# A change to a kernel

A Trainium2 kernel in raw Bass. Each change is traced through the code before it is run; then its result is given, and at the end why.

## The inputs

From the reference program:

~~~python
kernel_name = 'mk_audio_tower_d1_tok_aud1d768_r4_e2d1c7'
~~~

The reference program's inputs, by name, type and shape:

~~~text
x: float32 [64, 20000]
L0_tok_mel_filters: float32 [40, 51]
L0_tok_dct: float32 [13, 40]
L0_tok_w_proj: float32 [13, 192]
L0_tok_b_proj: float32 [192]
L0_attn_Wq: float32 [192, 192]
L0_attn_Wk: float32 [192, 192]
L0_attn_Wv: float32 [192, 192]
L0_attn_Wo: float32 [192, 192]
L0_attn_proj: float32 [64, 16]
L0_ffn_Wqk: float32 [192, 384]
L0_ffn_bqk: float32 [384]
L0_ffn_Wv: float32 [3, 192, 64]
L0_ffn_bv: float32 [3, 64]
L0_ffn_conv_w: float32 [64, 1, 3]
L0_ffn_conv_b: float32 [64]
L0_ffn_glob: float32 [4, 64]
L0_ffn_pos_bias: float32 [64, 64]
L0_ffn_Wg1: float32 [192, 32]
L0_ffn_bg1: float32 [32]
L0_ffn_Wg2: float32 [32, 3]
L0_ffn_bg2: float32 [3]
L0_ffn_Wp: float32 [192, 192]
L0_ffn_bp: float32 [192]
~~~

## The kernel

This version passes the check below. Parts that the changes do not touch are left out, as marked.

~~~python
import itertools
import concourse.bass as bass
from concourse import mybir
from contextlib import ExitStack
BATCH, AUDIO = 64, 20000
FRAME, STEP = 100, 160
S = 1 + (AUDIO - FRAME) // STEP
NFFT = FRAME // 2 + 1
NPOW = FRAME
NMEL, NMFCC, DIM = 40, 13, 192
NY = NMFCC + 1
NL = 3 * NMEL
KP = NL + 2
HW = DIM + NY
HEADS, DH, M = 12, 16, 64
HH = HEADS // 2
# ... lines 17 to 19 left out
SP = S + 1
KT = DIM // 2
G = 4
NG = BATCH // G
LN_EPS = 1e-5
LOG_EPS = 1e-6
LN_1E4 = 9.210340371976184
NEG = -1e30
PAIRS = [(0, 0), (0, 1), (0, 2), (1, 0), (1, 1), (2, 0)]
KY = len(PAIRS) * NY
KB = 3 * HEADS
KZ = KY + KB
ZW = 2 * KZ
def audio_tower(nc, ins, out):
    fp32, bf16, f32r = mybir.dt.float32, mybir.dt.bfloat16, mybir.dt.float32r
    ALU, ACT, AX = mybir.AluOpType, mybir.ActivationFunctionType, mybir.AxisListType.X
    ctx = ExitStack()
    def sb(name, shape, dt=fp32):
        return ctx.enter_context(nc.sbuf_tensor(name, shape, dt))
    def sem(name):
        return ctx.enter_context(nc.semaphore(name))
    with ctx:
        dft = sb("dft", [FRAME, NPOW])
        ident = sb("ident", [128, 128])
        identb = sb("identb", [128, 128], bf16)
        causalb = sb("causalb", [S, NE, S], bf16)
        ones = sb("ones", [128, 128])
        onesb = sb("onesb", [128, 128], bf16)
        bd = sb("bd", [128, 2])
        log_eps = sb("log_eps", [128, 1])
        neg_half = sb("neg_half", [128, G])
        mel2 = sb("mel2", [NPOW, NL])
        pd = sb("pd", [KP, HW])
        pdh = sb("pdh", [KP, HW], f32r)
        pdr = sb("pdr", [KP, HW], f32r)
        less_e = sb("less_e", [KP, 2])
        w_raw = sb("w_raw", [KY, 2 * DIM], bf16)
        w_q0 = sb("w_q0", [KY, HEADS * M], bf16)
        w_qe = sb("w_qe", [KZ, HEADS * M], bf16)
        w_ke = sb("w_ke", [KZ, HEADS * M], bf16)
        w_vo = sb("w_vo", [HH * NY, 2, DIM])
        f_w = sb("f_w", [128, 2, FW])
        f_bvg = sb("f_bvg", [3, DIM + NH])
        f_wh = sb("f_wh", [128, 2, FW], f32r)
        f_wl = sb("f_wl", [128, 2, FW], f32r)
        f_bqk = sb("f_bqk", [128, 3])
        f_bparts = sb("f_bparts", [3, DIM + NH], bf16)
        f_wp = sb("f_wp", [KT + 1, 2, DIM])
        f_wg2 = sb("f_wg2", [S, NE, NH + 1])
        less_b = sb("less_b", [3, 2])
        f_cw = sb("f_cw", [HD, 3])
        f_cb = sb("f_cb", [HD, 1])
        h_all = sb("h_all", [S, BATCH, HW])
        zt_all = sb("zt_all", [S, BATCH, ZW], bf16)
        ysT_all = sb("ysT_all", [KY, BATCH, S], bf16)
        y_all = sb("y_all", [S, BATCH, NY])
        yk_all = sb("yk_all", [S, BATCH, 3, NY + 1], bf16)
        own = ExitStack()
        def tmp(name, shape, dt=fp32):
            return own.enter_context(nc.sbuf_tensor(name, shape, dt))
        heads = tmp("heads", [KB, HEADS * M])
        headsb = tmp("headsb", [KB, HEADS * M], bf16)
        less_q = tmp("less_q", [KZ, 2])
        less_k = tmp("less_k", [KZ, 2])
        blk = tmp("blk", [KT, HH * NY])
        causal = tmp("causal", [S, S])
        dctx = tmp("dctx", [NY, KP])
        wpb = tmp("wpb", [NY, DIM])
        wpc = tmp("wpc", [NY, DIM])
        wrow = tmp("wrow", [NY, 2])
        wpcT = tmp("wpcT", [KT, 2, NY])
        wpcT6 = tmp("wpcT6", [KT, 2, KY])
        wqk_a = tmp("wqk_a", [KT, 2, 2 * DIM])
        wv_a = tmp("wv_a", [KT, 2, DIM])
        wo_a = tmp("wo_a", [KT, 2, DIM])
        projb = tmp("projb", [KT, HH * M])
        a6 = tmp("a6", [KT, 4, KB + KY + KB])
        avT = tmp("avT", [KT, 2, HH * NY])
        part = [[tmp(f"part{p}{i}", [KZ, HH * M], bf16) for i in range(2)] for p in range(2)]
        rest = [tmp(f"rest{i}", [KZ, HH * M]) for i in range(2)]
        bank = [ctx.enter_context(nc.psum_tensor(f"bank{i}", [128, 512], fp32)) for i in range(8)]
        w_in = sem("w_in")
        s_pe, s_act, s_dve, s_pool = sem("s_pe"), sem("s_act"), sem("s_dve"), sem("s_pool")
        first = [
            (wpb[:, :], ins["wpb"]), (dctx[:, :], ins["dctx"]), (ident[:, :], ins["ident"]),
            (wqk_a[:, :, 0:DIM], ins["wq"].rearrange("(t p) n -> p t n", t=2)),
            (wqk_a[:, :, DIM:2 * DIM], ins["wk"].rearrange("(t p) n -> p t n", t=2)),
            (wv_a[:, :, :], ins["wv"].rearrange("(t p) n -> p t n", t=2)),
            (blk[:, :], ins["blk"]), (projb[:, :], ins["projb"]),
            (wo_a[:, :, :], ins["wo"].rearrange("(t p) n -> p t n", t=2)),
            (less_q[:, :], ins["less_q"]), (less_k[:, :], ins["less_k"]), (heads[:, :], ins["heads"]),
        ]
        later = [
            (dft[:, :], ins["dft"]), (mel2[:, :], ins["mel2"]), (pd[:, DIM:HW], ins["dctxT"]), (less_e[:, :], ins["less_e"]),
            (bd[:, :], ins["bd"]), (causal[:, :], ins["causal"]),
            (f_w[:, 0, :], ins["f_w"][0:128, :]), (f_w[0:64, 1, :], ins["f_w"][128:DIM, :]),
            (f_w[64:128, 1, :], ins["f_w"][128:DIM, :]), (f_bqk[:, :], ins["f_bqk"]),
            (f_bvg[:, :], ins["f_bvg"].broadcast_to([3, DIM + NH])),
            (f_wp[0:KT, :, :], ins["f_wp"].rearrange("(t p) n -> p t n", t=2)),
            (f_wp[KT:KT + 1, 1, :], ins["f_bp"]),
            (f_wg2[:, :, :].rearrange("p e n -> p (e n)"), ins["f_wg2"].broadcast_to([S, NE * (NH + 1)])),
            (less_b[:, :], ins["less_b"]), (f_cw[:, :], ins["f_cw"]), (f_cb[:, :], ins["f_cb"]),
        ]
        loads = first + later
        def rep(x, lo, n):
            return a6[:, x, lo:lo + n]
        chunks = [(w_raw, slice(0, 2 * DIM), KY, less_k, [(wpcT6[:, t, :], wqk_a[:, t, :]) for t in range(2)])]
        for half in range(2):
            cols = slice(half * HH * M, (half + 1) * HH * M)
            chunks.append((w_q0, cols, KY, less_k, [(rep(half, KB, KY), projb[:, :])]))
            chunks.append((w_ke, cols, KY, less_k, [(rep(2 + half, KB, KY), projb[:, :])]))
            chunks.append((w_qe, cols, KZ, less_q, [(rep(half, 0, KZ), projb[:, :])]))
        NC = len(chunks)
        c_pe, c_p0, c_x1, c_p1, c_x2 = sem("c_pe"), sem("c_p0"), sem("c_x1"), sem("c_p1"), sem("c_x2")
        heads_b, heads_in = sem("heads_b"), sem("heads_in")
        w_later = sem("w_later")
        def issue(eng, half):
            for n, (dst, src) in enumerate(loads):
                if n % 2 == half:
                    eng.dma_start(dst, src).then_inc(w_in if n < len(first) else w_later, 16)
        with nc.Block() as block:
            @block.sync
            def _(sp):
                issue(sp, 0)
                sp.wait_ge(heads_b, 1)
# ... lines 145 to 151 stand in the diff
                for n in range(NC + 1):
                    if n < NC:
                        rows = chunks[n][2]
                        act.wait_ge(c_pe, n + 1)
                        if n >= 2:
                            act.wait_ge(c_x1, n - 1)
                        nc.scalar.activation(part[0][n % 2][0:rows, :], bank[4 + n % 4][0:rows, 0:HH * M], ACT.Copy)\
                            .then_inc(c_p0, 1)
                    if n > 0:
                        c = n - 1
                        rows = chunks[c][2]
                        act.wait_ge(c_x1, c + 1)
                        if c >= 2:
                            act.wait_ge(c_x2, c - 1)
                        nc.scalar.activation(part[1][c % 2][0:rows, :], rest[c % 2][0:rows, :], ACT.Copy).then_inc(c_p1, 1)
            @block.gpsimd
            def _(pool):
                nc.gpsimd.memset(a6[:, :, :], 0.0).then_inc(s_pool, 1)
                nc.gpsimd.memset(yk_all[:, :, :, :], 0.0).then_inc(s_pool, 1)
                pool.wait_ge(s_pool, 2)
                nc.gpsimd.memset(yk_all[:, :, 0, NY:NY + 1], 1.0)
                nc.gpsimd.memset(onesb[:, :], 1.0)
                nc.gpsimd.memset(ones[:, :], 1.0)
                nc.gpsimd.memset(log_eps[:, :], LOG_EPS)
                nc.gpsimd.memset(neg_half[:, :], -0.5)
                pool.wait_ge(w_in, 16 * len(first))
                nc.gpsimd.tensor_copy(headsb[:, :], heads[:, :]).then_inc(heads_b, 1)
            @block.tensor
            def _(pe):
                pe.wait_ge(w_in, 16 * len(first))
                nc.tensor.matmul(bank[0][0:KP, 0:DIM], dctx[:, :], wpb[:, :], start=True, stop=True)\
                    .then_inc(s_pe, 1)
# ... lines 184 to 201 left out
                for n, (dst, cols, rows, later_rows, terms) in enumerate(chunks):
                    if n >= 4:
                        pe.wait_ge(c_x1, n - 3)
                    for t, (l, r) in enumerate(terms):
                        last = nc.tensor.matmul(bank[4 + n % 4][0:rows, 0:HH * M], l, r, start=(t == 0),
# ... lines 207 to 209 left out
            def _(dve):
# ... lines 211 to 213 left out
                link(nc.vector.tensor_scalar(wrow[:, 1:2], wrow[:, 0:1], 1.0 / DIM, None, ALU.mult))
                link(nc.vector.tensor_scalar(wpc[:, :], wpb[:, :], wrow[:, 1:2], None, ALU.subtract))
# ... lines 216 to 220 left out
                for t in range(2):
                    link(nc.vector.tensor_copy(
                        wpcT6[:, t, :].rearrange("p (r n) -> p r n", n=NY),
                        wpcT[:, t:t + 1, :].broadcast_to([KT, len(PAIRS), NY])))
# ... lines 225 to 227 left out
                for n in range(4):
                    src = bank[2][0:KT, n * NY:(n + 1) * NY].rearrange("p (r n) -> p r n", r=1)
                    link(nc.vector.tensor_scalar(
                        a6[:, n, KB:KB + KY].rearrange("p (r n) -> p r n", n=NY),
                        src.broadcast_to([KT, len(PAIRS), NY]), 0.5, None, ALU.mult))
                for n in range(2):
                    src = bank[2][0:KT, (4 + n) * NY:(5 + n) * NY].rearrange("p (r n) -> p r n", r=1)
                    link(nc.vector.tensor_tensor(
                        avT[:, n, :].rearrange("p (r n) -> p r n", n=NY),
                        src.broadcast_to([KT, HH, NY]), blk[:, :].rearrange("p (r n) -> p r n", n=NY), ALU.mult))
# ... lines 238 to 241 left out
                for n in range(NC + 1):
                    if n < NC:
# ... lines 244 to 247 left out
                        nc.vector.scalar_tensor_tensor(rest[n % 2][0:rows, :], part[0][n % 2][0:rows, :], later_rows[0:rows, 0:1],
                                                       bank[4 + n % 4][0:rows, 0:HH * M], ALU.mult, ALU.add).then_inc(c_x1, 1)
                    if n > 0:
                        dst, cols, rows, later_rows, _ = chunks[n - 1]
                        dve.wait_ge(c_p1, n)
                        nc.vector.scalar_tensor_tensor(dst[0:rows, cols], part[1][(n - 1) % 2][0:rows, :], later_rows[0:rows, 1:2],
                                                       rest[(n - 1) % 2][0:rows, :], ALU.mult, ALU.add).then_inc(c_x2, 1)
                dve.wait_ge(w_later, 16 * len(later))
                link(nc.vector.tensor_copy(pdh[:, :], pd[:, :]))
                nc.vector.scalar_tensor_tensor(pdr[:, :], pdh[:, :], less_e[:, 1:2], pd[:, :], ALU.mult, ALU.add)
                nc.vector.tensor_copy(identb[:, :], ident[:, :])
                nc.vector.tensor_copy(causalb[:, :, :],
                                      causal[:, :].rearrange("p (e s) -> p e s", e=1).broadcast_to([S, NE, S]))
# ... lines 261 to 276 left out
        for j in range(unroll):
            step(i * unroll + j, j, i)
    for t in range(items, items + skew):
        step(t, t % unroll, t // unroll)
def there(t, items):
    return not isinstance(t, int) or 0 <= t < items
def wait(eng, s, n):
    if not isinstance(n, int) or n > 0:
        eng.wait_ge(s, n)
COUNTS = itertools.count()
def wait_apart(eng, s, n, *others):
    if isinstance(n, int):
        for x in (*others, (s, n)):
            wait(eng, *x)
        return
    with eng.register(f"count{next(COUNTS)}") as r:
        eng.reg_add(r, n, 0)
        for x in others:
            wait(eng, *x)
        eng.wait_ge(s, 1)
        eng.wait_ge(s, r)
def with_exitstack_sb(phase):
    def run(nc, sem, *rest):
        with ExitStack() as own:
            phase(nc, lambda name, shape, dt=mybir.dt.float32: own.enter_context(nc.sbuf_tensor(name, shape, dt)),
                  sem, *rest)
    return run
@with_exitstack_sb
def tokens(nc, sb, sem, bank, ins, out, v):
    fp32, bf16, f32r = mybir.dt.float32, mybir.dt.bfloat16, mybir.dt.float32r
    ALU, ACT = mybir.AluOpType, mybir.ActivationFunctionType
    ident, identb, dft, mel2, pdr, less_e, ones = (
# ... lines 309 to 314 stand in the diff
    xT = [sb(f"xT{i}", [FRAME, T]) for i in range(2)]
    power = [sb(f"power{i}", [NPOW, T]) for i in range(2)]
    logE = [sb(f"logE{i}", [NL, G, S]) for i in range(2)]
    logEh = [sb(f"logEh{i}", [NL, G, S], f32r) for i in range(2)]
    logEp = [sb(f"logEp{i}", [KP, G, SP], f32r) for i in range(2)]
    stats = [sb(f"stats{i}", [S, G, 6]) for i in range(2)]
    mv = [sb(f"mv{i}", [S, G, 2]) for i in range(2)]
    vare = [sb(f"vare{i}", [S, G]) for i in range(2)]
    rstd = [sb(f"rstd{i}", [S, G]) for i in range(2)]
    yrest = sb("yrest", [S, G, NY])
    bp0, bp1 = sb("bp0", [3, DIM + NH], bf16), sb("bp1", [3, DIM + NH], bf16)
    brest = sb("brest", [3, DIM + NH])
    x_in = [sem(f"x_in{i}") for i in range(2)]
    p_xT, p_dft, p_mel, p_hy, p_ysT = (sem(n) for n in ("p_xT", "p_dft", "p_mel", "p_hy", "p_ysT"))
    a_xT, a_pow, a_log, a_h = (sem(n) for n in ("a_xT", "a_pow", "a_log", "a_h"))
    d_stat, d_y, d_ysT, d_var, d_aggr, d_log = (sem(n) for n in ("d_stat", "d_y", "d_ysT", "d_var", "d_aggr", "d_log"))
    g_rstd, g_yk = sem("g_rstd"), sem("g_yk")
    B_XT, B_DFT, B_MEL, B_HY, B_YST = bank[0], bank[1], bank[2], bank[3:5], bank[5]
    SKEW = 7
    frames = ins["x"].rearrange("b (f s) -> f b s", s=STEP)
    def gsl(t):
        return bass.ds(t * G, G)
    with nc.Block() as block:
        @block.sync
        def _(sp):
            def step(t, j, i):
                if there(t, NG):
# ... lines 342 to 347 stand in the diff
                if there(t, NG):
                    wait(pe, x_in[j], (t - j) * 8 + 16)
                    wait(pe, a_xT, t)
                    for b in range(G):
                        last = nc.tensor.transpose(B_XT[0:FRAME, b * S:(b + 1) * S], xg[j][:, b, :], ident[0:S, 0:S])
                    last.then_inc(p_xT, 1)
                if there(t - 1, NG):
                    wait(pe, a_xT, t)
                    wait(pe, a_pow, t - 1)
                    nc.tensor.matmul(B_DFT[0:NPOW, 0:T], dft[:, :], xT[1 - j][:, :], start=True, stop=True)\
                        .then_inc(p_dft, 1)
                if there(t - 2, NG):
                    wait(pe, a_pow, t - 1)
                    wait(pe, a_log, t - 2)
                    nc.tensor.matmul(B_MEL[0:NL, 0:T], mel2[:, :], power[j][:, :], start=True, stop=True)\
                        .then_inc(p_mel, 1)
                if there(t - 3, NG):
                    wait(pe, d_log, t - 2)
                    wait(pe, a_h, t - 3)
                    for b in range(G):
                        last = nc.tensor.matmul(B_HY[b // 2][0:S, (b % 2) * HW:(b % 2 + 1) * HW],
                                                logEp[1 - j][:, b, 0:S], pdr[:, :], start=True, stop=True)
                    last.then_inc(p_hy, 1)
                if there(t - 6, NG):
                    wait(pe, d_y, 5 * (t - 5))
                    wait(pe, d_ysT, t - 6)
                    for b in range(G):
                        last = nc.tensor.matmul(B_YST[0:KY, b * S:(b + 1) * S], zt_all[:, (t - 6) * G + b, KB:KB + KY],
                                                identb[0:S, 0:S], start=True, stop=True)
                    last.then_inc(p_ysT, 1)
            pipeline(pe, step, NG, 2, SKEW)
        @block.scalar
        def _(act):
            def step(t, j, i):
                if there(t, NG):
# ... lines 383 to 385 left out
                if there(t - 1, NG):
# ... lines 387 to 389 left out
                if there(t - 2, NG):
                    wait(act, p_mel, t - 1)
                    wait(act, d_log, t - 3)
                    for x in (logE, logEh):
                        last = nc.scalar.activation(x[j][:, :, :], B_MEL[0:NL, 0:T].rearrange("p (b s) -> p b s", b=G), ACT.Ln,
                                                    bias=log_eps[0:NL, :])
                    last.then_inc(a_log, 1)
                if there(t - 3, NG):
                    wait(act, p_hy, t - 2)
                    for half in range(2):
                        last = nc.scalar.activation(
                            h_all[:, bass.ds((t - 3) * G + 2 * half, 2), :],
                            B_HY[half][0:S, 0:2 * HW].rearrange("p (b n) -> p b n", b=2), ACT.Copy)
                    last.then_inc(a_h, 1)
            pipeline(act, step, NG, 2, SKEW)
        @block.gpsimd
        def _(pool):
            def step(t, j, i):
                if there(t - 4, NG):
                    u = j
                    wait_apart(pool, d_var, t - 3)
                    nc.gpsimd.tensor_tensor(rstd[u][:, :], vare[u][:, :], neg_half[0:S, :], ALU.pow).then_inc(g_rstd, 1)
                if there(t - 6, NG):
                    z = zt_all[:, gsl(t - 6), KB:KB + KY].rearrange("p b (r n) -> p b r n", n=NY)
                    wait_apart(pool, d_y, 5 * (t - 5))
                    nc.gpsimd.tensor_copy(yk_all[:, gsl(t - 6), :, 0:NY], z[:, :, 1::2, :]).then_inc(g_yk, 1)
            pipeline(pool, step, NG, 2, SKEW)
        @block.vector
        def _(dve):
            def step(t, j, i):
                u = 1 - j
                if there(t - 3, NG):
                    wait(dve, a_log, t - 2)
# ... lines 423 to 462 stand in the diff
                    logEp[i][:, :, :], ones[0:KP, 0:SP].rearrange("p (b s) -> p b s", b=1).broadcast_to([KP, G, SP])))
            link(nc.vector.tensor_copy(f_wh[:, :, :], f_w[:, :, :]))
            link(nc.vector.tensor_tensor(f_wl[:, :, :], f_w[:, :, :], f_wh[:, :, :], ALU.subtract))
            link(nc.vector.tensor_copy(bp0[:, :], f_bvg[:, :]))
            link(nc.vector.scalar_tensor_tensor(brest[:, :], bp0[:, :], less_b[:, 0:1], f_bvg[:, :], ALU.mult, ALU.add))
            link(nc.vector.tensor_copy(bp1[:, :], brest[:, :]))
            link(nc.vector.scalar_tensor_tensor(f_bparts[:, :], bp1[:, :], less_b[:, 1:2], brest[:, :], ALU.mult, ALU.add))
            pipeline(dve, step, NG, 2, SKEW)
@with_exitstack_sb
def attention(nc, sb, sem, bank, ins, out, v):
    fp32, bf16 = mybir.dt.float32, mybir.dt.bfloat16
    ALU, ACT, AX = mybir.AluOpType, mybir.ActivationFunctionType, mybir.AxisListType.X
    ident, identb, ones = v["ident"], v["identb"], v["ones"]
    w_raw, w_q0, w_qe, w_ke, w_vo = v["w_raw"], v["w_q0"], v["w_qe"], v["w_ke"], v["w_vo"]
    h_all, zt_all, ysT_all, yk_all, onesb, bd = (v[n] for n in ("h_all", "zt_all", "ysT_all", "yk_all", "onesb", "bd"))
    f16 = mybir.dt.float16
    HALF = HH * M
    R1 = NY + 1
    mx_all = sb("mx_all", [S, BATCH, 2 * HEADS])
    dg_all = sb("dg_all", [S, BATCH, 2 * HEADS])
    mxk = sb("mxk", [S, G * HEADS])
    stab = sb("stab", [G * HEADS, 1])
    stabd = sb("stabd", [G * HEADS, G * HEADS])
    off0 = sb("off0", [S, G, 2 * HEADS])
    off = sb("off", [S, G, 2, HEADS])
    orest = sb("orest", [S, G, 2, HEADS])
    sq = [sb(f"sq{i}", [S, 2 * DIM]) for i in range(2)]
    zT = [sb(f"zT{i}", [KZ, 2, S], bf16) for i in range(2)]
    kf = [sb(f"kf{i}", [S, HEADS * M]) for i in range(2)]
    kh = [sb(f"kh{i}", [S, HEADS * M], f16) for i in range(2)]
    kl = [sb(f"kl{i}", [S, HEADS * M], f16) for i in range(2)]
    qf = [sb(f"qf{i}", [128, HH, S]) for i in range(2)]
    qh = [sb(f"qh{i}", [128, HH, 128], f16) for i in range(4)]
    ql = [sb(f"ql{i}", [128, HH, 128], f16) for i in range(4)]
    csum = sb("csum", [128, HH * R1])
    cbd = [sb(f"cbd{i}", [128, HH, 2, R1]) for i in range(2)]
    crest = [sb(f"crest{i}", [128, HH, 2, R1]) for i in range(2)]
    cpart = [[sb(f"cpart{p}{i}", [128, HH, 2, R1], bf16) for p in range(3)] for i in range(4)]
    rden = [sb(f"rden{i}", [S, HEADS]) for i in range(2)]
    rn = [sb(f"rn{i}", [S, HEADS * NY]) for i in range(2)]
    rnT = [sb(f"rnT{i}", [HH * NY, 2, S]) for i in range(2)]
    names = ["raw", "dash", "mxT", "stab", "z", "ek", "eq", "ctx", "num", "numT", "proj"]
    p = {n: sem(f"p_{n}") for n in names}
    a = {n: sem(f"a_{n}") for n in ("sq", "ek", "eq", "z", "c1", "c2", "numT")}
    d = {n: sem(f"d_{n}") for n in ("dg", "max", "mxk", "stab", "off", "csum", "cbd", "crest", "ql", "rden", "num", "h")}
    g = {n: sem(f"g_{n}") for n in ("kl", "ql", "c3", "off", "zero")}
    B_RAW, B_M, B_X, B_T, B_C, B_R = bank[0], bank[1:3], bank[3:5], bank[5], bank[6], bank[7]
    QD = 3
    Z, KQ, CT, NU, TR, PR = 6, 7, 8, 10, 11, 12
    with nc.Block() as block:
        @block.tensor
        def _(pe):
            pe.wait_ge(g["zero"], 8)
            def dash(t, c):
                w = (w_q0, w_ke)[c // 2]
                wait(pe, d["max"], 4 * t + c - 1)
                nc.tensor.matmul(B_M[c % 2][0:S, 0:HALF], ysT_all[:, t, :], w[0:KY, (c % 2) * HALF:(c % 2 + 1) * HALF],
                                 start=True, stop=True).then_inc(p["dash"], 1)
            def step(t, j, i):
                if there(t, BATCH):
                    wait(pe, a["sq"], t)
                    wait(pe, d["h"], t - PR)
                    nc.tensor.matmul(B_RAW[0:S, 0:2 * DIM], ysT_all[:, t, :], w_raw[:, :], start=True, stop=True)\
                        .then_inc(p["raw"], 1)
                    dash(t, 0)
                    dash(t, 1)
                b = t - KQ
                if there(b, BATCH):
                    wait(pe, a["z"], b + 1)
                    for half in range(2):
                        wait(pe, a["eq"], 2 * b - 1 + half)
                        nc.tensor.matmul(B_X[half][0:S, 0:HALF], zT[(j - KQ) % 2][:, 1, :],
                                         w_ke[:, half * HALF:(half + 1) * HALF], start=True, stop=True)\
                            .then_inc(p["ek"], 1)
                b = t - Z
                if there(b, BATCH):
                    wait(pe, g["off"], b - (j - Z) % G + G)
                    wait(pe, a["z"], b)
                    if j == 0 and there(t - 4, BATCH):
                        wait(pe, d["stab"], 2 * i - 1)
                    if j == 1 and there(t - 5, BATCH):
                        wait(pe, d["off"], 3 * i)
                    for n, lo in enumerate((0, KB)):
                        last = nc.tensor.matmul(B_T[0:KZ, n * S:(n + 1) * S], zt_all[:, b, lo:lo + KZ], identb[0:S, 0:S],
                                                start=True, stop=True)
                    last.then_inc(p["z"], 1)
                if there(t, BATCH):
                    dash(t, 2)
                    dash(t, 3)
                b = t - CT
                if there(b, BATCH):
                    wait(pe, g["kl"], b + 1)
                    wait(pe, a["numT"], b - 3)
                    y = yk_all[:, bass.ds(b, 1), :, :].rearrange("p b r n -> p b (r n)")
                    nc.tensor.matmul(B_C[:, 0:HH * 3 * R1], onesb[0:S, :], y.broadcast_to([S, HH, 3 * R1]),
                                     start=True, stop=False, skip_group_check=True)
                    for n in range(HH):
                        for x in (kh, kl):
                            last = nc.tensor.matmul(B_C[:, n * 3 * R1:(n + 1) * 3 * R1],
                                                    x[(j - CT) % 2][:, n * 128:(n + 1) * 128], y[:, 0, :],
                                                    start=False, stop=(x is kl), skip_group_check=True)
                    last.then_inc(p["ctx"], 1)
# ... lines 565 to 610 left out
                if j == 3 and there(t, BATCH):
# ... lines 612 to 614 left out
                    nc.tensor.transpose(B_T[0:G * HEADS, 0:S], mxk[:, :], ident[0:S, 0:S]).then_inc(p["mxT"], 1)
                if j == 0 and there(t - 4, BATCH):
# ... lines 617 to 619 left out
                    nc.tensor.matmul(B_T[0:S, 0:G * HEADS], ones[0:G * HEADS, 0:S], stabd[:, :], start=True, stop=True)\
# ... lines 621 to 668 left out
        def _(dve):
            def step(t, j, i):
                if j == 0 and there(t - 4, BATCH):
                    wait(dve, p["mxT"], i)
                    nc.vector.reduce_max(stab[:, :], B_T[0:G * HEADS, 0:S], AX).then_inc(d["stab"], 1)
                    wait(dve, d["stab"], 2 * i - 1)
                    nc.vector.tensor_scalar(stabd[:, :], ident[0:G * HEADS, 0:G * HEADS], stab[:, 0:1], None, ALU.mult)\
                        .then_inc(d["stab"], 1)
                if j == 1 and there(t - 5, BATCH):
                    grp = bass.ds(t - 5, G)
                    wait(dve, g["off"], t - 5)
                    nc.vector.tensor_scalar(off0[:, :, :], dg_all[:, grp, :], -0.5, LN_1E4, ALU.mult, ALU.add)\
                        .then_inc(d["off"], 1)
                    wait(dve, d["off"], 3 * i - 2)
                    nc.vector.tensor_tensor(off[:, :, 0, :], off0[:, :, 0:HEADS], mx_all[:, grp, 0:HEADS], ALU.subtract)\
                        .then_inc(d["off"], 1)
                    wait(dve, p["stab"], i)
                    nc.vector.tensor_tensor(off[:, :, 1, :], off0[:, :, HEADS:2 * HEADS],
                                            B_T[0:S, 0:G * HEADS].rearrange("p (b h) -> p b h", b=G), ALU.subtract)\
                        .then_inc(d["off"], 1)
                b = t - CT - 1
                if there(b, BATCH):
# ... lines 691 to 693 left out
                    nc.vector.tensor_tensor(crest[u][:, :, :, :], cbd[u][:, :, :, :], cpart[(j - CT - 1) % 4][0][:, :, :, :],
                                            ALU.subtract).then_inc(d["crest"], 1)
                if there(t, BATCH):
                    for c in range(4):
                        wait(dve, p["dash"], 4 * t + 1 + c)
                        nc.vector.reduce_max(mx_all[:, t, c * HH:(c + 1) * HH],
                                             B_M[c % 2][0:S, 0:HALF].rearrange("p (h m) -> p h m", m=M), AX)\
# ... lines 701 to 704 left out
                if j == 3 and there(t, BATCH):
                    wait_apart(dve, d["max"], 4 * t + 4)
                    wait(dve, p["mxT"], i)
                    nc.vector.tensor_copy(mxk[:, :].rearrange("p (b h) -> p b h", b=G),
                                          mx_all[:, bass.ds(t - 3, G), HEADS:2 * HEADS]).then_inc(d["mxk"], 1)
                b = t - CT
                if there(b, BATCH):
# ... lines 712 to 717 left out
                    nc.vector.tensor_tensor(cbd[(j - CT) % 2][:, :, :, :],
                                            csum[:, :].rearrange("p (n w r) -> p n w r", n=HH, w=1).broadcast_to([128, HH, 2, R1]),
                                            bd[:, :].rearrange("p (n w r) -> p n w r", n=1, r=1).broadcast_to([128, HH, 2, R1]),
                                            ALU.mult).then_inc(d["cbd"], 1)
                b = t - NU
                if there(b, BATCH):
                    u = (j - NU) % 2
                    num = B_R[0:S, 0:HEADS * R1].rearrange("p (h r) -> p h r", h=HEADS)
# ... lines 726 to 729 left out
                    nc.vector.tensor_tensor(rn[u][:, :].rearrange("p (h r) -> p h r", h=HEADS), num[:, :, 0:NY],
                                            rden[u][:, :].rearrange("p (h r) -> p h r", r=1).broadcast_to([S, HEADS, NY]),
                                            ALU.mult).then_inc(d["num"], 1)
                b = t - KQ
                if there(b, BATCH):
                    wait(dve, a["eq"], 2 * b + 2)
                    wait(dve, p["num"], b - 3)
                    nc.vector.tensor_tensor(ql[(j - KQ) % 4][:, 0:QD, 0:S], qf[(j - KQ) % 2][:, 0:QD, :],
                                            qh[(j - KQ) % 4][:, 0:QD, 0:S], ALU.subtract).then_inc(d["ql"], 1)
                b = t - PR
                if there(b, BATCH):
                    wait(dve, p["proj"], b + 1)
                    nc.vector.tensor_tensor(h_all[:, b, 0:DIM], B_RAW[0:S, 0:DIM], h_all[:, b, 0:DIM], ALU.add)\
# ... lines 743 to 745 left out
        def _(pool):
# ... lines 747 to 749 left out
            def step(t, j, i):
                b = t - CT - 2
                if there(b, BATCH):
                    wait_apart(pool, a["c2"], b + 1, (p["num"], b - 3))
                    nc.gpsimd.tensor_tensor(cpart[(j - CT - 2) % 4][2][:, :, :, :], crest[(j - CT) % 2][:, :, :, :],
                                            cpart[(j - CT - 2) % 4][1][:, :, :, :], ALU.subtract).then_inc(g["c3"], 1)
                if j == 1 and there(t - 5, BATCH):
                    c = t - 5
                    z = zt_all[:, bass.ds(c, G), :].rearrange("p b (w c) -> p b w c", w=2)
                    wait_apart(pool, d["off"], 3 * i)
                    nc.gpsimd.tensor_copy(z[:, :, :, 0:HEADS], off[:, :, :, :]).then_inc(g["off"], 1)
                    wait_apart(pool, g["off"], c + 1)
                    nc.gpsimd.tensor_tensor(orest[:, :, :, :], off[:, :, :, :], z[:, :, :, 0:HEADS], ALU.subtract)\
                        .then_inc(g["off"], 1)
                    wait_apart(pool, g["off"], c + 2)
                    nc.gpsimd.tensor_copy(z[:, :, :, HEADS:2 * HEADS], orest[:, :, :, :]).then_inc(g["off"], 1)
                    wait_apart(pool, g["off"], c + 3)
                    nc.gpsimd.tensor_tensor(z[:, :, :, 2 * HEADS:3 * HEADS], orest[:, :, :, :],
                                            z[:, :, :, HEADS:2 * HEADS], ALU.subtract).then_inc(g["off"], 1)
                b = t - KQ
                if there(b, BATCH):
                    wait_apart(pool, a["ek"], 2 * b + 2, (p["ctx"], b - 1))
                    nc.gpsimd.tensor_tensor(kl[(j - KQ) % 2][:, :], kf[(j - KQ) % 2][:, :], kh[(j - KQ) % 2][:, :],
                                            ALU.subtract).then_inc(g["kl"], 1)
                if there(b, BATCH):
                    wait_apart(pool, a["eq"], 2 * b + 2, (p["num"], b - 3))
                    nc.gpsimd.tensor_tensor(ql[(j - KQ) % 4][:, QD:HH, 0:S], qf[(j - KQ) % 2][:, QD:HH, :],
                                            qh[(j - KQ) % 4][:, QD:HH, 0:S], ALU.subtract).then_inc(g["ql"], 1)
            pipeline(pool, step, BATCH, 4, PR, peel=PR + 1)
@with_exitstack_sb
def ffn(nc, sb, sem, bank, ins, out, v):
# ... lines 781 to 785 left out
    h_all, ones, onesb, f32r = v["h_all"], v["ones"], v["onesb"], mybir.dt.float32r
    V1 = HD + 1
    SCALE = HD ** -0.5
    stats = [sb(f"f_stats{i}", [S, 6]) for i in range(2)]
    mv = [sb(f"f_mv{i}", [S, 2]) for i in range(2)]
    vare = [sb(f"f_vare{i}", [S, 1]) for i in range(2)]
    rstd = [sb(f"f_rstd{i}", [S, 1]) for i in range(2)]
# ... lines 793 to 822 left out
    g = {n: sem(f"fg_{n}") for n in ("set", "rstd", "prod", "gate", "shift", "less", "keep", "kept")}
# ... lines 824 to 832 left out
    with nc.Block() as block:
        @block.sync
        def _(sp):
            def step(t, j, i):
                b = t - OT
                if there(b, BATCH):
                    wait(sp, d["out"], b + 1)
                    sp.dma_start(out[b, :, :], h_all[:, b, 0:DIM]).then_inc(stored, 16)
            pipeline(sp, step, BATCH, 8, OT)
            sp.wait_ge(stored, 16 * BATCH)
# ... lines 843 to 984 left out
        def _(dve):
# ... lines 986 to 990 left out
            def step(t, j, i):
# ... lines 992 to 997 left out
                if there(t, BATCH):
                    nc.vector.bn_stats(stats[u][:, :], h_all[:, t, 0:DIM]).then_inc(d["stat"], 1)
                if there(m, BATCH):
                    wait(dve, d["rden"], m + 1)
                    wait(dve, d["top"], groups(i, j, MT) + 1)
                    nc.vector.tensor_tensor(mixw[um][:, :], rden[um][:, :], top[(j - MT) % 8 // 4][:, (j - MT) % 4, :],
                                            ALU.mult).then_inc(d["mixw"], 1)
                if there(n, BATCH):
                    s = (j - ZT) % 4
                    wait(dve, a["zT"], n + 1)
                    nc.vector.tensor_tensor(zTh[un][0:64, 1, s, 0:S], B_ZT[64:128, S:2 * S], zTh[un][64:128, 1, s, 0:S],
                                            ALU.subtract)
                if there(m, BATCH):
                    wait(dve, p["mixT"], m - 1)
                    wait(dve, d["mixw"], m + 1)
                    nc.vector.tensor_tensor(mixed[um][:, :].rearrange("p (e d) -> p e d", e=NE), mix[:, :, 0:HD],
                                            mixw[um][:, :].rearrange("p (e n) -> p e n", n=1).broadcast_to([S, NE, HD]),
                                            ALU.mult).then_inc(d["mix"], 1)
                if there(n, BATCH):
                    nc.vector.tensor_tensor(zTl[un][:, s, 0:S], B_ZT[:, 0:S], zTh[un][:, 0, s, 0:S],
                                            ALU.subtract).then_inc(d["zT"], 1)
                if there(t, BATCH):
                    wait_apart(dve, d["stat"], t + 1)
                    nc.vector.bn_aggr(mv[u][:, :], stats[u][:, :]).then_inc(d["aggr"], 1)
# ... lines 1022 to 1025 left out
                if there(t, BATCH):
                    wait(dve, g["rstd"], t - 1)
                    wait(dve, d["aggr"], t + 1)
                    nc.vector.tensor_scalar(vare[u][:, :], mv[u][:, 1:2], LN_EPS, None, ALU.add).then_inc(d["var"], 1)
                if there(r, BATCH):
                    wait(dve, p["probT"], r - 1)
                    wait(dve, d["smax"], r + 1)
                    nc.vector.tensor_tensor(prob[ur][:, :, :], src,
                                            smax[ur][:, :].rearrange("p (e n) -> p e n", n=1).broadcast_to([S, NE, S]),
                                            ALU.subtract).then_inc(d["prob"], 1)
                b = t - ZS
                if there(b, BATCH):
                    u = (j - ZS) % 2
                    wait(dve, g["rstd"], b + 1)
                    wait(dve, p["zT"], b - 1)
                    nc.vector.tensor_scalar(z[u][:, :], h_all[:, b, 0:DIM], mv[u][:, 0:1], rstd[u][:, 0:1],
                                            ALU.subtract, ALU.mult).then_inc(d["z"], 1)
                b = t - CV
                if (j - CV) % 4 == 0 and there(b, BATCH):
# ... lines 1045 to 1048 left out
                    nc.vector.tensor_scalar(y, x[:, :, 1:S + 1], f_cw[:, 1:2], f_cb[:, 0:1], ALU.mult, ALU.add)\
                        .then_inc(d["conv"], 1)
                    wait(dve, d["conv"], 3 * c + 1)
                    nc.vector.scalar_tensor_tensor(y, x[:, :, 0:S], f_cw[:, 0:1], y,
                                                   ALU.mult, ALU.add).then_inc(d["conv"], 1)
                    wait(dve, d["conv"], 3 * c + 2)
                    nc.vector.scalar_tensor_tensor(y, x[:, :, 2:S + 2], f_cw[:, 2:3], y,
                                                   ALU.mult, ALU.add).then_inc(d["conv"], 1)
                b = t - LG
                if (j - LG) % 4 == 0 and there(b, BATCH):
# ... lines 1059 to 1065 left out
                    nc.vector.tensor_tensor(lexp[:, :, :], logit[:, :, :], col(lmax[:, :]).broadcast_to([S, G, NE]), ALU.subtract)\
# ... lines 1067 to 1076 left out
                if (j - LG - 3) % 4 == 0 and there(b, BATCH):
# ... lines 1078 to 1083 left out
                    nc.vector.tensor_tensor(top[u][:, :, :], keep[:, :, :], col(grec[:, :]).broadcast_to([S, G, NE]), ALU.mult)\
                        .then_inc(d["top"], 1)
                b = t - OT
                if there(b, BATCH):
                    wait(dve, p["out"], b + 1)
                    nc.vector.tensor_tensor(h_all[:, b, 0:DIM], B_OUT[0:S, 0:DIM], h_all[:, b, 0:DIM], ALU.add)\
# ... lines 1090 to 1092 left out
        def _(pool):
# ... lines 1094 to 1106 left out
            def step(t, j, i):
                b = t - LG
                if (j - LG) % 4 == 0 and there(b, BATCH):
                    c, u = groups(i, j, LG), (j - LG) % 8 // 4
                    wait_apart(pool, a["hid"], b + 4, (d["logit"], c))
                    nc.gpsimd.tensor_tensor(
                        gprod[:, :, :, :],
                        hid[u][:, :, :].rearrange("p b (e n) -> p b e n", e=1).broadcast_to([S, G, NE, NH + 1]),
                        f_wg2[:, :, :].rearrange("p (b e) n -> p b e n", b=1).broadcast_to([S, G, NE, NH + 1]),
                        ALU.mult).then_inc(g["prod"], 1)
                b = t
                if there(b, BATCH):
# ... lines 1119 to 1121 left out
                    nc.gpsimd.tensor_tensor(rstd[u][:, :], vare[u][:, :], neg_half[0:S, 0:1], ALU.pow).then_inc(g["rstd"], 1)
                b = t - LG - 1
                if (j - LG - 1) % 4 == 0 and there(b, BATCH):
                    c = groups(i, j, LG + 1)
                    wait_apart(pool, d["lrec"], c + 1)
                    nc.gpsimd.tensor_tensor(gate[:, :, :], lexp[:, :, :], col(lrec[:, :]).broadcast_to([S, G, NE]), ALU.mult)\
                        .then_inc(g["gate"], 1)
                    wait_apart(pool, g["gate"], c + 1)
                    nc.gpsimd.tensor_tensor(gexp[:, :, :], gate[:, :, :], col(lrec[:, :]).broadcast_to([S, G, NE]), ALU.subtract)\
                        .then_inc(g["shift"], 1)
                    nc.gpsimd.tensor_tensor(less[:, :, 0:2], gate[:, :, 0:1].broadcast_to([S, G, 2]), gate[:, :, 1:3],
                                            ALU.subtract).then_inc(g["less"], 1)
                    nc.gpsimd.tensor_tensor(less[:, :, 2], gate[:, :, 1], gate[:, :, 2], ALU.subtract).then_inc(g["less"], 1)
# ... lines 1135 to 1137 left out
                    nc.gpsimd.tensor_tensor(drop[:, :, 0], less[:, :, 0], less[:, :, 1], ALU.mult).then_inc(g["less"], 1)
                    nc.gpsimd.tensor_tensor(both[:, :], less[:, :, 0], less[:, :, 2], ALU.mult).then_inc(g["less"], 1)
                    wait_apart(pool, g["less"], 6 * c + 5)
                    nc.gpsimd.tensor_tensor(drop[:, :, 1], less[:, :, 2], both[:, :], ALU.subtract).then_inc(g["less"], 1)
                b = t - LG - 2
                if (j - LG - 2) % 4 == 0 and there(b, BATCH):
# ... lines 1144 to 1146 left out
                    nc.gpsimd.tensor_scalar(keep[:, :, 0:2], drop[:, :, :], -1.0, 1.0, ALU.mult, ALU.add).then_inc(g["keep"], 1)
# ... lines 1148 to 1150 left out
                    nc.gpsimd.tensor_tensor(keep[:, :, :], keep[:, :, :], gexp[:, :, :], ALU.mult).then_inc(g["kept"], 1)
# ... lines 1152 to 1154 left out
def kernel(**inputs):
# ... lines 1156 to 1165 left out
    heads = np.tile(np.arange(HEADS)[:, None] == np.arange(HEADS * M)[None, :] // M, (3, 1)).astype(f32)
    less_q, less_k = np.zeros((KZ, 2), f32), np.zeros((KZ, 2), f32)
    for i, (_, w) in enumerate(PAIRS):
        less_q[KB + i * NY:KB + (i + 1) * NY, 0:w] = -1.0
# ... lines 1170 to 1173 left out
    consts = {
# ... lines 1175 to 1178 left out
        "bd": (np.arange(128)[:, None] // M == np.arange(2)[None, :]).astype(f32),
# ... lines 1180 to 1186 left out
    projb = np.zeros((KT, HH * M), f32)
    for h in range(HH):
        projb[h * DH:(h + 1) * DH, h * M:(h + 1) * M] = pre("attn_proj").T
    order = [0, 1, 3, 4, 2, 5]
# ... lines 1191 to 1213 left out
~~~

## The check

Each version is built for the chip and then run in the instruction-level simulator with its race detector on. The run must end, and the outputs must be finite and agree with the reference within bounds. A version can fail by a data race, a semaphore race, a deadlock, NaN or inf, wrong values, a read of memory that it has not written, or a refusal by the build. The simulator fills memory that was never written with NaN and refuses most reads of bytes that still belong to an earlier tile.

## Change 1, to the kernel above

~~~diff
--- before.py
+++ after.py
@@ -145,7 +145,6 @@
                 sp.dma_start(w_ke[KY:KZ, :], headsb[:, :]).then_inc(heads_in, 16)
                 sp.wait_ge(c_x2, NC)
                 sp.dma_start(w_qe[0:KB, :], headsb[:, :]).then_inc(heads_in, 16)
-                sp.wait_ge(heads_in, 32)
             @block.scalar
             def _(act):
                 issue(act, 1)
@@ -309,6 +308,7 @@
         v[n] for n in ("ident", "identb", "dft", "mel2", "pdr", "less_e", "ones"))
     h_all, zt_all, ysT_all, y_all, yk_all = v["h_all"], v["zt_all"], v["ysT_all"], v["y_all"], v["yk_all"]
     log_eps, neg_half = v["log_eps"], v["neg_half"]
+    heads_in = v["heads_in"]
     f_w, f_wh, f_wl, f_bvg, f_bparts, less_b = (v[n] for n in ("f_w", "f_wh", "f_wl", "f_bvg", "f_bparts", "less_b"))
     T = G * S
     xg = [sb(f"xg{i}", [S, G, FRAME]) for i in range(2)]
@@ -342,6 +342,7 @@
                     wait(sp, p_xT, t - 1)
                     sp.dma_start(xg[j][:, :, :], frames[:, gsl(t), 0:FRAME]).then_inc(x_in[j], 16)
             pipeline(sp, step, NG, 2, 0, peel=2)
+            sp.wait_ge(heads_in, 32)
         @block.tensor
         def _(pe):
             def step(t, j, i):
@@ -423,40 +424,53 @@
                     wait(dve, p_hy, t - 4)
                     nc.vector.scalar_tensor_tensor(logEp[u][0:NL, :, 0:S], logEh[u][:, :, :], less_e[0:NL, 0:1],
                                                    logE[u][:, :, :], ALU.mult, ALU.add).then_inc(d_log, 1)
-                if there(t - 4, NG):
-                    wait(dve, a_h, t - 3)
-                    for b in range(G):
-                        last = nc.vector.bn_stats(stats[j][:, b, :], h_all[:, (t - 4) * G + b, 0:DIM])
-                    last.then_inc(d_stat, 1)
-                    wait_apart(dve, d_stat, t - 3)
+                v, c = t - 4, t - 5
+                if there(c, NG):
+                    y = y_all[:, gsl(c), :]
+                    y4 = y_all[:, gsl(c), :].rearrange("p b (r n) -> p b r n", r=1)
+                    r4 = yrest[:, :, :].rearrange("p b (r n) -> p b r n", r=1)
+                    z = zt_all[:, gsl(c), KB:KB + KY].rearrange("p b (r n) -> p b r n", n=NY)
+                def moments(b):
+                    return nc.vector.bn_stats(stats[j][:, b, :], h_all[:, v * G + b, 0:DIM])
+                if there(v, NG):
+                    wait(dve, a_h, v + 1)
+                    moments(0)
+                if there(c, NG):
+                    wait(dve, g_rstd, c + 1)
+                    nc.vector.tensor_tensor(y, h_all[:, gsl(c), DIM:HW],
+                                            rstd[1 - j][:, :].rearrange("p (b n) -> p b n", n=1).broadcast_to([S, G, NY]),
+                                            ALU.mult).then_inc(d_y, 1)
+                if there(v, NG):
+                    moments(1)
+                if there(c, NG):
+                    wait(dve, d_y, 5 * c + 1)
+                    nc.vector.tensor_copy(z[:, :, 0:3, :], y4.broadcast_to([S, G, 3, NY])).then_inc(d_y, 1)
+                if there(v, NG):
+                    moments(2)
+                if there(c, NG):
+                    wait(dve, d_y, 5 * c + 2)
+                    nc.vector.tensor_tensor(yrest[:, :, :], y, z[:, :, 0, :], ALU.subtract).then_inc(d_y, 1)
+                if there(v, NG):
+                    moments(3).then_inc(d_stat, 1)
+                if there(c, NG):
+                    wait(dve, d_y, 5 * c + 3)
+                    nc.vector.tensor_copy(z[:, :, 3:5, :], r4.broadcast_to([S, G, 2, NY])).then_inc(d_y, 1)
+                if there(v, NG):
+                    wait_apart(dve, d_stat, v + 1)
                     for b in range(G):
                         last = nc.vector.bn_aggr(mv[j][:, b, :], stats[j][:, b, :])
                     last.then_inc(d_aggr, 1)
-                    wait(dve, d_aggr, t - 3)
-                    wait(dve, g_rstd, t - 5)
+                if there(c, NG):
+                    wait(dve, d_y, 5 * c + 4)
+                    nc.vector.tensor_tensor(z[:, :, 5, :], yrest[:, :, :], z[:, :, 3, :], ALU.subtract).then_inc(d_y, 1)
+                if there(v, NG):
+                    wait(dve, d_aggr, v + 1)
+                    wait(dve, g_rstd, v - 1)
                     nc.vector.tensor_scalar(vare[j][:, :], mv[j][:, :, 1], LN_EPS, None, ALU.add).then_inc(d_var, 1)
                 if there(t - 6, NG):
                     wait(dve, p_ysT, t - 5)
                     nc.vector.tensor_copy(ysT_all[:, gsl(t - 6), :],
                                           B_YST[0:KY, 0:T].rearrange("p (b n) -> p b n", b=G)).then_inc(d_ysT, 1)
-                if there(t - 5, NG):
-                    c = t - 5
-                    y = y_all[:, gsl(c), :]
-                    z = zt_all[:, gsl(c), KB:KB + KY].rearrange("p b (r n) -> p b r n", n=NY)
-                    wait(dve, g_rstd, c + 1)
-                    nc.vector.tensor_tensor(y, h_all[:, gsl(c), DIM:HW],
-                                            rstd[1 - j][:, :].rearrange("p (b n) -> p b n", n=1).broadcast_to([S, G, NY]),
-                                            ALU.mult).then_inc(d_y, 1)
-                    wait(dve, d_y, 5 * c + 1)
-                    y4 = y_all[:, gsl(c), :].rearrange("p b (r n) -> p b r n", r=1)
-                    nc.vector.tensor_copy(z[:, :, 0:3, :], y4.broadcast_to([S, G, 3, NY])).then_inc(d_y, 1)
-                    wait(dve, d_y, 5 * c + 2)
-                    nc.vector.tensor_tensor(yrest[:, :, :], y, z[:, :, 0, :], ALU.subtract).then_inc(d_y, 1)
-                    wait(dve, d_y, 5 * c + 3)
-                    r4 = yrest[:, :, :].rearrange("p b (r n) -> p b r n", r=1)
-                    nc.vector.tensor_copy(z[:, :, 3:5, :], r4.broadcast_to([S, G, 2, NY])).then_inc(d_y, 1)
-                    wait(dve, d_y, 5 * c + 4)
-                    nc.vector.tensor_tensor(z[:, :, 5, :], yrest[:, :, :], z[:, :, 3, :], ALU.subtract).then_inc(d_y, 1)
             link = Chain(dve, sem("f_parts"))
             for i in range(2):
                 link(nc.vector.tensor_copy(
~~~

### Trace

**Step 1. The hunks.**
- Hunk 1, first block, `sync`: drops `sp.wait_ge(heads_in, 32)` after two DMAs that read `headsb` and write `w_ke[KY:KZ]` and `w_qe[0:KB]`.
- Hunk 2, `tokens`: binds `heads_in = v["heads_in"]`.
- Hunk 3, `tokens`, `sync`: adds `sp.wait_ge(heads_in, 32)` after the pipeline of `xg` loads.
- Hunk 4, `tokens`, `vector`: binds local `v, c = t - 4, t - 5`, adds `moments(b)`, and interleaves the statistics of group v with the y/z chain of group c. It touches `stats`, `mv`, `vare`, `yrest`, `y_all`, `zt_all`, `d_stat`, `d_aggr`, `d_var` and `d_y`.

**Step 2. Do the destinations of the two DMAs still land before use?** `w_ke` and `w_qe` are next read by the matmuls of `attention`. The moved wait stands at the end of the `sync` queue of `tokens`, and 32 is the full count of two DMAs at 16 each. The destinations are covered, provided the blocks follow one another.

**Step 3. What else did the removed wait protect?** The source, `headsb`. It is made by `tmp`, not `sb`: `headsb = tmp("headsb", [KB, HEADS * M], bf16)`, in the stack `own = ExitStack()`, separate from `ctx`. The line that closes `own` is in lines 261 to 276, left out. Can the printed sizes show whether `own` must close?

Persistent bytes per partition: `h_all` 64·206·4 = 52736, `zt_all` 64·240·2 = 30720, `ysT_all` 16000, `yk_all` 5760, `y_all` 3584, and some tens of KiB of constants and weights. The `tmp` tensors come to about 25 KB. `attention` adds roughly 60 KB. The full total cannot be formed because FW and other constants are not printed. The separate stack exists to free the temporaries, and every printed reader of them (`causal`, `wqk_a`, `rest`, `part`) is in the first block. Its natural end is before `tokens`, which allocates from a stack of its own.

**Step 4. Which new tensors fall on `headsb`?** Taking the space of `own` as reused from its base in allocation order:
- `heads` is 768·4 = 3072 bytes, at 0 to 3072.
- `headsb` is 768·2 = 1536 bytes, at 3072 to 4608, on partitions 0 to 35.
- S = 1 + 19900//160 = 125 and T = 500.
- `xg0` is 4·100·4 = 1600 bytes, at 0 to 1600. `xg1` is at 1600 to 3200. `xT0` is 2000 bytes, at 3200 to 5200.

So `xg1` covers bytes 3072 to 3200 of `headsb` on partitions 0 to 35, and `xT0` covers the rest.

**Step 5. Is any write of those bytes ordered after the DMA reads?** In the first block `sync` does `sp.wait_ge(c_x2, NC)`, issues the second DMA, and its code ends. In `tokens` its first trips are t=0, `wait(sp, p_xT, -1)`, and t=1, `wait(sp, p_xT, 0)`. `wait` emits nothing for n ≤ 0, so `xg0` and `xg1` are loaded at once. No wait on `heads_in` lies between.

Does the common queue give an order? The Trainium skill's page on DMA says DMAs through one engine are not ordered and that the issuing engine must wait on the completion semaphore. It does say descriptors start in order within one queue of one SDMA engine, and that a later completion implies an earlier read has finished. But nothing orders DMAs across the 16 engines, and the shapes differ: k is 12 for the 36-partition copy and 5 for the 125-partition load, so the same partition can be handled by different engines. The read of `headsb` and the write of `xg1` are unordered.

**Step 6. The same for `xT0`.** ACT writes it after `p_xT`, which follows the `x_in` of group 0 only. That chain does not contain `heads_in`. The DMA read of `headsb` is therefore not ordered with ACT's write either. An end-of-block meeting of the engines would not supply the order: the completion of a DMA is told by its semaphore, and `sync` no longer waits for it. The old wait, as the last line of the `sync` block, is the only printed one.

**Step 7. Does the shadowed `v` break hunk 4?** `v` is local to `step`, and `moments` closes over that local. The printed body of `step` uses no dictionary lookup, and hunk 2 reads `v["heads_in"]` outside it. Whether the dictionary holds `heads_in` rests on the left-out call line.

**Step 8. The interleaved counts.** At t=4, v=0 and c=-1: four `moments` run, `d_stat` rises to 1, then come `wait_apart(d_stat, 1)`, bn_aggr, and `wait(d_aggr, 1)`, with `g_rstd` at -1 skipped. At t=5, v=1 and c=0: `wait(dve, g_rstd, 1)` is met by Pool from `d_var` 1, set at t=4. `d_y` then runs 1, 2, 3, 4, 5, each step waiting for the previous value. At the last trip, t=20 with NG=16, v=16 is absent and c=15 waits `g_rstd` 16, whose `d_var` came at t=19. No cycle.

**Step 9. Reuse in hunk 4.** `yrest` is rewritten after `wait(d_y, 5c+2)`, which covers the prior group's 5c increments. `rstd[1 - j]` matches parity (t-5)%2. Pool rewrites it only after the `d_var` of group c+2, queued on DVE after the reader at c, whose completion later `d_y` waits have seen. `stats[j]` was last read by a bn_aggr already waited on through `d_aggr`. PE and Pool still wait `5 * (t - 5)`, reached once z is complete. The ysT copy waits on `p_ysT` t-5, whose `d_y` inputs came a trip earlier. This hunk holds.

**Step 10. Weighing.** The vector reordering closes on its waits. The moved wait covers the destinations but not the source: `headsb` is a temporary whose bytes `xg1` and `xT0` take over, with writes that no semaphore orders after the DMA read. The forecast is a data race at the start of `tokens`. The remaining doubt is where the left-out lines close `own` and how the space is placed.

Verdict before the run: it fails with a data race (chance of passing: 24 in 100).

### Result

The version failed with a data race.

~~~text
RaceCondition: Single-core race (core 0)
WRITE(xg1) without proper synchronization with prior op READ(headsb) that updates heads_in to 32, but this WRITE only waited on heads_in >= 0. Both are SDMA packets (numbered per (queue, engine) ring, over the whole run, in the order their producers registered them): prior is packets on HWDGE queue of SP (qSPDynamicHW) engines 0,1,2,3,4,5,6,7,8,9,10,11 (#16 on engine 0); current is packets on HWDGE queue of SP (qSPDynamicHW) engines 0,1,2,3,4 (#18 on engine 0): the two DMAs spray these bytes over their engines differently (or the simulator does not know which engine moves which byte of one of  [cut]
Prior Instruction I-70 :  SP DMACopy wait:S[c_x2]>=7 out=[dt.bfloat16@w_qe_set:[[768, 36], [1, 768]]] in=[dt.bfloat16@headsb_set:[[768, 36], [1, 768]]] queue=qSPDynamicHW mode=Copy oob_is_err=True cce_op=AluOpType.bypass single_packet=False ant_dge_precooked=False  update:S[heads_in]+=16
Current Instruction I-270 :  SP DMACopy out=[dt.float32@xg1_set:[[400, 125], [100, 4], [1, 100]]] in=[dt.float32@in_x_set+80000:[[160, 125], [20000, 4], [1, 100]]] queue=qSPDynamicHW mode=Copy oob_is_err=True cce_op=AluOpType.bypass single_packet=False ant_dge_precooked=True  update:S[x_in1]+=16
~~~

## Trying a fix

Steps 3 to 5 of the trace already found this fault: I-70 is the second heads_in DMA, reading headsb, and I-270 is the t=1 load of xg1, which waited only on heads_in >= 0. Steps 4 and 6 name the same exposure for xT0, so the wait has to precede both loads.

~~~diff
--- before.py
+++ after.py
@@ -342,6 +342,6 @@
                     wait(sp, p_xT, t - 1)
                     sp.dma_start(xg[j][:, :, :], frames[:, gsl(t), 0:FRAME]).then_inc(x_in[j], 16)
+            sp.wait_ge(heads_in, 32)
             pipeline(sp, step, NG, 2, 0, peel=2)
-            sp.wait_ge(heads_in, 32)
         @block.tensor
         def _(pe):
~~~

SP now sees both DMAs complete before it issues xg0 or xg1. ACT's write of xT0 inherits that order through x_in0 and p_xT. The wait stays out of the first block, with no new count or space. By the printed sizes no other early writer meets headsb. Likely remaining risks are placement that differs from that estimate and a second fault hidden in the interleaved vector step, though its waits appear closed. Chance of passing: 87 in 100.

The patched version passed the check.

The run confirms that waiting on `heads_in` before the `xg` loads satisfies the check, and that hunk 4 passes beside it; hunk 4 was not tested alone. The patched version was not run on a chip. The patch cures the fault by ordering `xg1` directly and `xT0` through the load of `xg0`. It gives up the overlap of the first `xg` loads with the two `headsb` DMAs. The clearance of other early writers rests on assumed placement.

## Why change 1 failed

The deciding rule, in the Trainium skill's page on DMA, is that nothing orders DMAs across the 16 engines; the issuing engine has to wait on the first DMA's completion semaphore. In the passing kernel `sp.wait_ge(heads_in, 32)` at the end of the first block protected the bytes of `headsb` before `tokens` reused them. On a chip the fault is real: x samples could reach `w_qe` (not run).

The trace in hindsight. The forecast was right, by the right cause. Step 5 decided it, on the reuse found in steps 3 and 4.

One false count: step 8, "At the last trip, t=20". With NG = 16 and SKEW = 7 the trips run to t=22; 20 is the last with c present. Nothing depends on it.

Steps 3 and 4 rested on left-out lines and on assumed placement. The message confirms that `xg1` takes bytes of `headsb`, but not the exact offsets. Step 7's doubt is settled: the build got past `v["heads_in"]`. Step 6's second pair, `xT0`, was never reported; the patched version orders it whether or not the two overlap. That version keeps the vector hunk, which agrees with the waits in steps 8 and 9.

To carry over. When a wait on a DMA's semaphore is moved later, check the source as well as the destination: if the source's bytes are released or rewritten in between, find what orders the first write to them after the read. Sharing a queue gives that order only between packets on the same DMA engine, and these two DMAs spread their bytes over 12 and 5 engines.
